# First row group's masks, tables and matmuls moved ahead of the fast/general branch, with the general path's f2 operand rebuilt

A Trainium2 kernel in raw Bass, reviewed for correctness before it was run.

## The reference

~~~python
import numpy as np
import jax
import jax.numpy as jnp
def _softmax(x, axis=-1):
    return jax.nn.softmax(x, axis=axis)
def _gelu(x):
    return jax.nn.gelu(x, approximate=True)
def _silu(x):
    return jax.nn.silu(x)
def _sigmoid(x):
    return jax.nn.sigmoid(x)
def _layernorm(x, axis=-1, eps=1e-05):
    m = jnp.mean(x, axis=axis, keepdims=True)
    v = jnp.var(x, axis=axis, keepdims=True)
    return (x - m) / jnp.sqrt(v + eps)
def _scatter_add(tgt, idx, src, axis=0):
    return tgt.at[idx].add(src)
def _segment_sum(src, seg, n):
    return jax.ops.segment_sum(src, seg, n)
kernel_name = 'mk_adj_resnorm_d1_adj_r2_b0c785'
def setup_inputs(seed: int=0):
    np.random.seed(seed)
    _w = jnp.asarray
    def _rec_inputs():
        import jax
        import jax.numpy as jnp
        _gk = jax.random.key(seed)
        x = -0.0005207 + 1.001 * jax.random.normal(jax.random.fold_in(_gk, 1), (4096, 128), jnp.float32)
        _a = jax.random.bernoulli(jax.random.fold_in(_gk, 2), 0.00390625, (4096, 4096))
        _a = jnp.logical_or(_a, jnp.swapaxes(_a, -1, -2))
        _a = jnp.logical_or(_a, jnp.eye(4096, dtype=bool))
        adj = _a.astype(jnp.int32)
        return (x, adj)
    x, adj = _rec_inputs()
    def _L0_gnn_setup():
        import jax, jax.numpy as jnp
        import numpy as np
        N = 4096
        IN_CH = 128
        HID = 128
        NEG_INF = -1000000000.0
        key = jax.random.key(seed)
        ks = jax.random.split(key, 7)
        inlayer = jax.random.normal(ks[0], (N, IN_CH), dtype=jnp.float32)
        adj_mat = jax.random.randint(ks[1], (N, N), 0, 2, dtype=jnp.int32)
        s0 = (6.0 / (IN_CH + HID)) ** 0.5
        s1 = (6.0 / (HID + 1)) ** 0.5
        W = jax.random.uniform(ks[2], (HID, IN_CH), jnp.float32, -s0, s0)
        w1 = jax.random.uniform(ks[3], (1, HID), jnp.float32, -s1, s1)
        b1 = jax.random.uniform(ks[4], (1,), jnp.float32, -s1, s1)
        w2 = jax.random.uniform(ks[5], (1, HID), jnp.float32, -s1, s1)
        b2 = jax.random.uniform(ks[6], (1,), jnp.float32, -s1, s1)
        return {'inlayer': inlayer, 'adj_mat': adj_mat, 'W': W, 'w1': w1, 'b1': b1, 'w2': w2, 'b2': b2}
    _L0_gnn_all = _L0_gnn_setup()
    _L0_gnn_in = {k: v for k, v in _L0_gnn_all.items() if k in ('W', 'w1', 'b1', 'w2', 'b2')}
    del _L0_gnn_all
    return {'x': x, 'adj': adj, 'L0_gnn_W': _L0_gnn_in['W'], 'L0_gnn_w1': _L0_gnn_in['w1'], 'L0_gnn_b1': _L0_gnn_in['b1'], 'L0_gnn_w2': _L0_gnn_in['w2'], 'L0_gnn_b2': _L0_gnn_in['b2']}
def reference(x, adj, L0_gnn_W, L0_gnn_w1, L0_gnn_b1, L0_gnn_w2, L0_gnn_b2):
    import jax
    import jax.numpy as jnp
    def _L0_gnn_ref(inlayer, adj_mat, W, w1, b1, w2, b2):
        import jax, jax.numpy as jnp
        import numpy as np
        N = 4096
        IN_CH = 128
        HID = 128
        NEG_INF = -1000000000.0
        in_fts = W @ inlayer.T
        f1 = (w1 @ in_fts).T + b1
        f2 = (w2 @ in_fts).T + b2
        logits = f1 + f2.T
        bias_mat = jnp.where(adj_mat > 0, 0.0, NEG_INF).astype(logits.dtype)
        coefs = jax.nn.softmax(jax.nn.leaky_relu(logits) + bias_mat, axis=-1)
        vals = coefs @ inlayer
        return vals
    x = _layernorm(x + _L0_gnn_ref(x, adj, L0_gnn_W, L0_gnn_w1, L0_gnn_b1, L0_gnn_w2, L0_gnn_b2), axis=-1)
    return x
_drawn_inputs = setup_inputs
def setup_inputs(seed=0):
    import zlib
    import numpy as np
    out = dict(_drawn_inputs(seed))
    spreads = {}
    factors = {}
    for name, (base, spread) in spreads.items():
        noise = np.random.default_rng([zlib.crc32(name.encode()), seed]).standard_normal(out[name].shape)
        drawn = base * np.exp(spread * noise) if base else spread * noise
        out[name] = jnp.asarray(drawn.astype(out[name].dtype))
    for name, factor in factors.items():
        out[name] = (out[name] * factor).astype(out[name].dtype)
    return out
~~~

## The kernel before

This version passed the check below.

Parts that the change does not touch are left out, as marked.

~~~python
from contextlib import ExitStack
import concourse.bass as bass
from concourse import mybir
ALU = mybir.AluOpType
ACT = mybir.ActivationFunctionType
F32 = mybir.dt.float32
F16 = mybir.dt.float16
FP8 = mybir.dt.float8e5
I32 = mybir.dt.int32
U32 = mybir.dt.uint32
U8 = mybir.dt.uint8
I8 = mybir.dt.int8
AX_X = mybir.AxisListType.X
P = 128
SQ = 32
NEG_SLOPE = 0.01
NEG_INF = 1.0e9
EPS = 1.0e-5
SCALE = 1024.0
PAT_MIN = 2.0 ** -14
F2_SPAN = 17.0
F_ABS = 31.0
X_MAX = 30.0
X_MIN = 2.0 ** -6
def gat_kernel(nc, x, adj, W, w1, b1, w2, b2, out):
    N, D = x.shape
    NT = N // P
    QT = 4
    NQ = NT // QT
    A = P // SQ
    JA = N // A
    KB = 4
    NB = JA // (SQ * KB)
    NK = NB * KB
    G = P // SQ
    DV = D + 1
    XG = KB
    NXG = NK // XG
    BCH = 4
    CN = NK // BCH
    PW = 2 * P
    QW = QT * P
# ... lines 43 to 48 left out
    with ExitStack() as ctx:
        def sb(name, shape, dt):
            return ctx.enter_context(nc.sbuf_tensor(name, shape, dt))
        def sem(name):
            return ctx.enter_context(nc.semaphore(name))
# ... lines 54 to 119 left out
        ps = ctx.enter_context(nc.psum_tensor("ps", [P, 8, 512], F32))
# ... lines 121 to 170 left out
        y_done = sem("y_done")
        bn_step = sem("bn_step")
        mv_ready = sem("mv_ready")
        rstd_ready = sem("rstd_ready")
        out_ready = sem("out_ready")
        last_step = sem("last_step")
        last_ready = sem("last_ready")
        last_var_ready = sem("last_var_ready")
        last_rstd_ready = sem("last_rstd_ready")
        last_stored = sem("last_stored")
        out_stored = [sem(f"out_stored{i}") for i in range(2)]
        g_adj_in = sem("g_adj_in")
        g_f2_made = sem("g_f2_made")
        g_f2_ready = sem("g_f2_ready")
        g_step = sem("g_step")
        g_max_ready = sem("g_max_ready")
        g_exp_ready = sem("g_exp_ready")
        g_turned = sem("g_turned")
        g_pt_ready = sem("g_pt_ready")
        g_sum_made = sem("g_sum_made")
        g_out_ready = sem("g_out_ready")
        g_rstd = sem("g_rstd")
        g_stored = sem("g_stored")
        flag_ready = sem("flag_ready")
        steps_begun = {e.engine: sem(f"steps_begun_{n}") for n, e in
# ... lines 196 to 202 left out
        def fast(eng):
            eng.wait_ge(flag_ready, 1)
            return eng.value_load(flag[0:1, 0:1], min_val=0, max_val=1)
        def apart(eng):
            eng.sem_inc(steps_begun[eng.engine], 1)
        @block.sync
        def _(sp):
            sp.dma_start(wsb[:, :], W).then_inc(w_in, 16)
            for h in range(BCH):
                two = slice(h * NB // BCH, (h + 1) * NB // BCH)
                for a in range(A):
                    sp.dma_start(xl[a * SQ:(a + 1) * SQ, :].rearrange("r (b n) -> r b n", b=NB)[:, two],
                                 x_cols[a][:, two]).then_inc(xl_in[h], 16)
            def load_adj(t, slot):
                for a in range(A):
                    dst = nat[a * SQ:(a + 1) * SQ, slot, :].rearrange("s (g c) -> s g c", g=G)
                    sp.dma_start(dst, adj_v[t, a]).then_inc(nat_in[slot], 16)
            load_adj(0, 0)
            load_adj(1, 1)
            sp.dma_start(xn[:, :, :], x_rows).then_inc(xn_in, 16)
            go = fast(sp)
            with sp.If(go):
# ... lines 225 to 249 left out
            with sp.Else():
# ... lines 251 to 261 left out
                store_rows(NT - 1)
                sp.wait_ge(g_stored, 16 * NT)
            sp.nop()
        @block.gpsimd
        def _(pool):
            pool.memset(ident[:, :], 0.0).then_inc(ident_zero, 1)
            pool.memset(ones[:, :], 1.0)
            pool.memset(mhalf[:, :], -0.5)
# ... lines 270 to 284 left out
            with pool.If(go):
                PSTEPS = 6
                def quad(q, s):
# ... lines 288 to 291 left out
                    pool.tensor_tensor(ntot[:, :, :], post[:, s, 0, :, 0:DV], post[:, s, 0, :, DV:2 * DV],
                                       ALU.add).then_inc(sums_added, 1)
                    pool.wait_ge(rec_step, 3 * q + 3)
                    pool.wait_ge(xsum_ready, 1)
                    pool.tensor_tensor(isox[:, :, :], xsum[:, None, :].to_broadcast([P, QT, DV]),
                                       iso[:, :, None].to_broadcast([P, QT, DV]),
                                       ALU.mult).then_inc(pool_step, 1)
                    pool.wait_ge(pool_step, PSTEPS * q + 2)
                    pool.tensor_tensor(ntot[:, :, :], ntot[:, :, :], isox[:, :, :], ALU.add).then_inc(pool_step, 1)
                    pool.wait_ge(pool_step, PSTEPS * q + 3)
                    if not isinstance(q, int):
                        pool.wait_ge(out_stored[s], 8 * (q - s))
                    pool.tensor_tensor(ybt[:, s], ntot[:, :, 0:D],
                                       rec[:, :, None].to_broadcast([P, QT, D]),
                                       ALU.mult).then_inc(pool_step, 1)
                    pool.wait_ge(pool_step, PSTEPS * q + 4)
                    pool.wait_ge(xn_in, 16)
                    pool.tensor_tensor(ybt[:, s], ybt[:, s], xn[:, bass.ds(QT * q, QT), :],
                                       ALU.add).then_inc(y_done, 1)
                    pool.wait_ge(mv_ready, q + 1)
                    apart(pool)
                    pool.tensor_scalar(vpe[:, :], mv[:, s, :, 1], EPS, None, ALU.add).then_inc(pool_step, 1)
                    pool.wait_ge(pool_step, PSTEPS * q + 5)
                    pool.tensor_tensor(rstd[:, s], vpe[:, :], mhalf[:, :], ALU.pow).then_inc(rstd_ready, 1)
# ... lines 316 to 319 left out
                    pool.tensor_tensor(ybt[:, s], ybt[:, s], rstd[:, s, :, None].to_broadcast([P, QT, D]),
                                       ALU.mult).then_inc(out_ready, 1)
                quad(0, 0)
                quad(1, 1)
# ... lines 324 to 331 left out
            with pool.Else():
                with pool.Fori(0, NT) as t:
                    pool.wait_ge(mv_ready, t + 1)
                    apart(pool)
                    pool.tensor_scalar(vpe[:, 0:1], mv[:, 0, 0, 1:2], EPS, None, ALU.add).then_inc(pool_step, 1)
                    pool.wait_ge(pool_step, t + 1)
                    pool.tensor_tensor(rstd[:, 0, 0:1], vpe[:, 0:1], mhalf[:, 0:1], ALU.pow).then_inc(g_rstd, 1)
            pool.nop()
        @block.scalar
        def _(act):
            act.dma_start(w12[:, 0:1], w1.rearrange("o h -> h o")).then_inc(w12_in, 16)
            act.dma_start(w12[:, 1:2], w2.rearrange("o h -> h o")).then_inc(w12_in, 16)
            act.dma_start(b12[:, 0:1], b1.partition_broadcast(P)).then_inc(b12_in, 16)
            act.dma_start(b12[:, 1:2], b2.partition_broadcast(P)).then_inc(b12_in, 16)
            def signs(q, s, b0, b1):
                for b in range(b0, b1):
                    for k in range(KB):
                        n = b * KB + k
                        ins = act.activation(sgn_b[s][:, b, :, k], f1b[:, bass.ds(q * QW, QW)], ACT.Sign,
                                             bias=nf2l[:, n:n + 1], scale=-1.0)
                    ins.then_inc(sign_ready, 1)
            def spread_out(b):
                act.wait_ge(f1_made, b + 1)
                act.activation(f1b[:, :].rearrange("p (a b r k) -> p b k a r", a=A, b=NB, r=SQ)[:, b],
                               ps[:, 4 + b % 2, :].rearrange("p (k a r) -> p k a r", k=KB, a=A), ACT.Identity,
                               bias=b12[:, 0:1]).then_inc(f1b_ready, 1)
            def split_x(i):
                m, h = i // BCH, i % BCH
                act.wait_ge(y_ready, i + 1)
                act.activation(btv[m][:, h * CN:(h + 1) * CN, 0:DV], ybuf[:, h], ACT.Copy).then_inc(hi_ready, 1)
            act.wait_ge(consts_ready, 1)
            act.activation(ac[:, 0, 0:1], ones[:, 0:1], ACT.Copy)
            for b in range(NXG):
                if b < NXG // 2:
                    act.wait_ge(x_turned, b + 1)
                    act.activation(xT[:, b * 512:(b + 1) * 512], ps[:, b % 4, :], ACT.Copy).then_inc(xT_ready[0], 1)
                if b == 1:
                    act.wait_ge(b12_in, 32)
                if b:
                    spread_out(b - 1)
                if b == QT:
                    act.wait_ge(f1b_ready, QT)
                    act.wait_ge(nf2l_ready, 1)
                    signs(0, 0, 0, 1)
                if b == QT + 1:
                    act.wait_ge(nF2_ready, 1)
                    act.activation(be[:, :], f2l[:, :], ACT.Exp, bias=nF2[:, 0:1]).then_inc(exp_ready, 1)
                    act.activation(de[:, :], f2l[:, :], ACT.Exp, scale=NEG_SLOPE).then_inc(exp_ready, 1)
            spread_out(NXG - 1)
            for i in range(BCH):
                signs(0, 0, i + 1, i + 2)
                split_x(i)
            go = fast(act)
            with act.If(go):
                for i in range(BCH, 2 * BCH):
                    if i + 1 < NB:
                        signs(0, 0, i + 1, i + 2)
                    split_x(i)
                act.wait_ge(ea_ready, 1)
                act.activation(ac[:, :, :], ea[:, :, :], ACT.Exp).then_inc(rows_ready, 1)
                act.wait_ge(rows_ready, 1)
                def evacuate(q, s, c):
                    act.wait_ge(sums_made, QT * q + c + 1)
                    if c == 0 and not (isinstance(q, int) and q < 2):
                        act.wait_ge(sums_added, q - 1)
                    for m in range(2):
                        ins = act.activation(post[:, s, m, c, :], ps[:, 2 * (c % 2) + m, 0:2 * DV], ACT.Copy,
                                             scale=ac[:, m, bass.ds(QT * q + c, 1)])
                    ins.then_inc(sums_out, 1)
                def quad(q, s, more=True):
                    for c, (b0, b1) in enumerate(((0, 3), (3, 6), (6, 8), (8, 8))):
                        if more and b1 > b0:
                            if c == 0:
                                if not (isinstance(q, int) and q == 0):
                                    act.wait_ge(minus_ready, 2 * q)
                            signs(q + 1, 1 - s, b0, b1)
                        evacuate(q, s, c)
# ... lines 409 to 423 left out
        def _(dve):
            dve.wait_ge(w12_in, 32)
            dve.wait_ge(consts_ready, 1)
            for m in range(2):
                dve.tensor_scalar(wbc[:, m, :], ones[:, :], w12[:, m:m + 1], None, ALU.mult).then_inc(wbc_ready, 1)
            dve.wait_ge(v_made, 1)
            dve.tensor_copy(vsb[:, :, :].rearrange("p m n -> p (m n)"), ps[:, 6, 0:3 * P]).then_inc(vsb_ready, 1)
            def spread_stats(j):
                dve.wait_ge(stat_turned, j + 1)
                dve.tensor_reduce(stmax[:, j:j + 1], ps[0:2, 7, (1 + j) * P:(2 + j) * P], AX_X,
                                  ALU.max).then_inc(stmax_ready, 1)
                dve.wait_ge(stmax_ready, j + 1)
                dve.tensor_scalar(stdiag[:, 2 * j:2 * j + 2], ident[0:2, 0:2], stmax[:, j:j + 1], None,
                                  ALU.mult).then_inc(diag_ready, 1)
                dve.wait_ge(gst_made, j + 1)
                dve.tensor_copy(gst[:, 2 * j:2 * j + 2], ps[:, 7, 64 + 2 * j:66 + 2 * j]).then_inc(gst_ready, 1)
                dve.wait_ge(gst_ready, j + 1)
            def scale_x(i):
                m, h = i // BCH, i % BCH
                part = slice(h * CN, (h + 1) * CN)
                if i >= BCH:
                    dve.wait_ge(table_ready, i - BCH + 1)
                dve.tensor_copy(ybuf[:, h, :, D], cs[:, m, part])
                dve.tensor_tensor(ybuf[:, h, :, 0:D], xl_chunk(h),
                                  cs[:, m, part, None].to_broadcast([P, CN, D]),
                                  ALU.mult).then_inc(y_ready, 1)
            def edge_bytes(u, c):
                dve.wait_ge(nat_in[c], 16 * A * (u + 1))
                apart(dve)
                dve.tensor_scalar(mnt[:, 0, c * NK * P:(c + 1) * NK * P].bitcast(FP8), nat[:, c, :], 0,
                                  None, ALU.is_gt, saturate=False).then_inc(cast_done, 1)
            def turn_words(u, c):
                dve.wait_ge(cast_done, 2 * u + c + 1)
                dve.transpose(mt_w[:, :, c * P:(c + 1) * P].rearrange("p b (g s) -> p g b s", g=G),
                              mn_w[:, c * NK * SQ:(c + 1) * NK * SQ].rearrange("p (g b r) -> p g b r", g=G, b=NB)
                              ).then_inc(turn_done, 1)
            def xv_product(h):
                dve.wait_ge(xl_in[h], 16 * A)
                dve.tensor_tensor(xv_chunk(h), xl_chunk(h), v2_rows, ALU.mult).then_inc(xv_dve, 1)
            def f2_sum(h):
                dve.wait_ge(xv_pool if h % 2 else xv_dve, h // 2 + 1)
                dve.tensor_reduce(f2raw[:, h * CN:(h + 1) * CN], xv_chunk(h), AX_X, ALU.add).then_inc(f2raw_ready, 1)
            def xT_out(b):
                dve.wait_ge(x_turned, b + 1)
                dve.tensor_copy(xT[:, b * 512:(b + 1) * 512], ps[:, b % 4, :]).then_inc(xT_ready[1], 1)
            def x_largest(h):
                dve.wait_ge(xl_in[h], 16 * A)
                dve.tensor_reduce(xmax[:, h:h + 1], xl_chunk(h).rearrange("p n d -> p (n d)"), AX_X, ALU.max,
                                  apply_absolute_value=True).then_inc(xmax_ready, 1)
            dve.wait_ge(vsb_ready, 1)
            xv_product(0)
# ... lines 475 to 480 left out
            f2_sum(3)
            dve.wait_ge(f2raw_ready, BCH)
            dve.wait_ge(b12_in, 32)
            dve.tensor_scalar(nf2l[:, :], f2raw[:, :], b12[:, 1:2], -1.0, ALU.add, ALU.mult).then_inc(nf2l_ready, 1)
            dve.tensor_scalar(f2l[:, :], f2raw[:, :], b12[:, 1:2], None, ALU.add).then_inc(f2l_ready, 1)
            dve.wait_ge(f2l_ready, 1)
            dve.tensor_reduce(stat[:, 0:1], f2l[:, :], AX_X, ALU.max)
            dve.tensor_reduce(stat[:, 1:2], f2l[:, :], AX_X, ALU.min, negate=True).then_inc(stat_ready, 1)
            xT_out(5)
            spread_stats(0)
            dve.tensor_scalar(nF2[:, :], gst[:, 0:1], -1.0, None, ALU.mult).then_inc(nF2_ready, 1)
            xT_out(6)
            xT_out(7)
            dve.wait_ge(exp_ready, 1)
            dve.tensor_scalar(p2[:, :].bitcast(I32), be[:, :].bitcast(I32), 0x7F800000, None,
                              ALU.bitwise_and).then_inc(tab_step, 1)
            dve.wait_ge(tab_step, 1)
            dve.tensor_scalar(p2[:, :], p2[:, :], PAT_MIN, None, ALU.max).then_inc(tab_step, 1)
            dve.wait_ge(tab_step, 2)
            dve.tensor_copy(pat[:, :], p2[:, :], saturate=False)
            dve.reciprocal(rp[:, :], p2[:, :]).then_inc(tab_step, 1)
            dve.wait_ge(tab_step, 3)
            dve.scalar_tensor_tensor(out=cs[:, 0, :], in0=be[:, :], scalar=SCALE, in1=rp[:, :],
                                     op0=ALU.mult, op1=ALU.mult).then_inc(tab_step, 1)
            dve.wait_ge(exp_ready, 2)
            dve.tensor_scalar(cs[:, 1, :], de[:, :], SCALE, None, ALU.mult).then_inc(tab_step, 1)
            dve.wait_ge(tab_step, 5)
            scale_x(0)
            for h in range(1, BCH):
                x_largest(h)
            scale_x(1)
            dve.wait_ge(f1n_made, 1)
            dve.tensor_copy(f1n[:, :], ps[:, 6, 0:NT]).then_inc(f1n_ready, 1)
            edge_bytes(0, 0)
            dve.wait_ge(f1n_ready, 1)
            dve.tensor_reduce(stat[:, 2:3], f1n[:, :], AX_X, ALU.max, apply_absolute_value=True)
            dve.wait_ge(xmax_ready, BCH)
            dve.tensor_reduce(stat[:, 3:4], xmax[:, :], AX_X, ALU.max).then_inc(stat_ready, 1)
            spread_stats(1)
            dve.tensor_tensor(rng[:, 0:1], gst[:, 0:1], gst[:, 1:2], ALU.add).then_inc(rng_step, 1)
            dve.scalar_tensor_tensor(out=rng[:, 1:2], in0=gst[:, 0:1], scalar=gst[:, 1:2], in1=gst[:, 2:3],
                                     op0=ALU.max, op1=ALU.add).then_inc(rng_step, 1)
            dve.wait_ge(rng_step, 2)
            dve.tensor_scalar(rng[:, 2:3], rng[:, 0:1], F2_SPAN, None, ALU.is_le).then_inc(rng_step, 1)
            dve.wait_ge(rng_step, 3)
            dve.scalar_tensor_tensor(out=rng[:, 3:4], in0=rng[:, 1:2], scalar=F_ABS, in1=rng[:, 2:3],
                                     op0=ALU.is_le, op1=ALU.mult).then_inc(rng_step, 1)
            dve.wait_ge(rng_step, 4)
            dve.scalar_tensor_tensor(out=rng[:, 0:1], in0=gst[:, 3:4], scalar=X_MAX, in1=rng[:, 3:4],
                                     op0=ALU.is_le, op1=ALU.mult).then_inc(rng_step, 1)
            dve.wait_ge(rng_step, 5)
            dve.scalar_tensor_tensor(out=flag[:, :], in0=gst[:, 3:4], scalar=X_MIN, in1=rng[:, 0:1],
                                     op0=ALU.is_ge, op1=ALU.mult).then_inc(flag_ready, 1)
            turn_words(0, 0)
            scale_x(2)
            scale_x(3)
            dve.wait_ge(xsum_made, 1)
            dve.tensor_reduce(xsum[:, 0:D], ps[:, 4, :].rearrange("p (k d) -> p d k", d=D), AX_X,
                              ALU.add).then_inc(xsum_ready, 1)
            dve.tensor_scalar(gsum[:, :], f1n[:, :], gst[:, 0:1], None, ALU.add).then_inc(tab_step, 1)
            edge_bytes(0, 1)
            dve.wait_ge(tab_step, 6)
            dve.scalar_tensor_tensor(out=mrow[:, :], in0=gsum[:, :], scalar=NEG_SLOPE, in1=gsum[:, :],
                                     op0=ALU.mult, op1=ALU.max).then_inc(tab_step, 1)
            turn_words(0, 1)
            go = fast(dve)
            with dve.If(go):
                dve.wait_ge(tab_step, 7)
                dve.tensor_tensor(ea[:, 0, :], gsum[:, :], mrow[:, :], ALU.subtract)
                dve.scalar_tensor_tensor(out=ea[:, 1, :], in0=f1n[:, :], scalar=NEG_SLOPE, in1=mrow[:, :],
                                         op0=ALU.mult, op1=ALU.subtract).then_inc(ea_ready, 1)
                def plus(q, s, h, blocks):
                    for b in blocks:
                        dve.wait_ge(sign_ready, NB * q + b + 1)
                        ins = dve.scalar_tensor_tensor(out=mask_w[h][0][:, b, :],
                                                       in0=sgn_w[s][:, b, h * PW:(h + 1) * PW],
                                                       scalar=pat[:, :].bitcast(U32)[:, b:b + 1],
                                                       in1=mt_w[:, b, :], op0=ALU.bitwise_and,
                                                       op1=ALU.bitwise_and)
                    return ins
                def minus(s, h):
                    dve.scalar_tensor_tensor(out=mask_w[h][1][:, :, :], in0=sgn_w[s][:, :, h * PW:(h + 1) * PW],
                                             scalar=0xFFFFFFFF, in1=mt_w[:, :, :], op0=ALU.bitwise_xor,
                                             op1=ALU.bitwise_and).then_inc(minus_ready, 1)
                def pair(u, q, s, h, between=None):
                    edge_bytes(u, 0)
                    edge_bytes(u, 1)
                    turn_words(u, 0)
                    turn_words(u, 1)
                    if between:
                        between()
                    dve.wait_ge(turn_done, 2 * u + 2)
                    if not (isinstance(u, int) and u < 2):
                        dve.wait_ge(sums_made, 2 * u - 2)
                    plus(q, s, h, range(NB)).then_inc(plus_ready, 1)
                    minus(s, h)
                def weights(q, s):
                    dve.wait_ge(sums_added, q + 1)
                    dve.tensor_scalar(iso[:, :], ntot[:, :, D], 0.0, None, ALU.is_equal).then_inc(rec_step, 1)
                    dve.wait_ge(rec_step, 3 * q + 1)
                    dve.scalar_tensor_tensor(out=den[:, :], in0=iso[:, :], scalar=float(N), in1=ntot[:, :, D],
                                             op0=ALU.mult, op1=ALU.add).then_inc(rec_step, 1)
                    dve.wait_ge(rec_step, 3 * q + 2)
                    dve.reciprocal(rec[:, :], den[:, :]).then_inc(rec_step, 1)
                def moments(q, s):
                    dve.wait_ge(y_done, q + 1)
                    for c in range(QT):
                        dve.bn_stats(bns[:, s, c, :], ybt[:, s, c, :]).then_inc(bn_step, 1)
                    dve.wait_ge(bn_step, QT * (q + 1))
                    apart(dve)
                    for c in range(QT):
                        ins = dve.bn_aggr(mv[:, s, c, :], bns[:, s, c, :])
                    ins.then_inc(mv_ready, 1)
                def quad(q, s):
                    pair(2 * q, q, s, 0)
                    weights(q - 2, s)
                    pair(2 * q + 1, q, s, 1, between=lambda: moments(q - 2, s))
                scale_x(BCH)
                dve.wait_ge(turn_done, 2)
                plus(0, 0, 0, range(NB // 2))
                scale_x(BCH + 1)
                plus(0, 0, 0, range(NB // 2, NB)).then_inc(plus_ready, 1)
                scale_x(BCH + 2)
                minus(0, 0)
                scale_x(BCH + 3)
                dve.wait_ge(y_ready, 2 * BCH)
                pair(1, 0, 0, 1)
                pair(2, 1, 1, 0)
                pair(3, 1, 1, 1)
                with dve.Fori(1, NQ // 2) as turn:
                    quad(2 * turn, 0)
                    quad(2 * turn + 1, 1)
                q, s = NQ - 1, 1
                TAIL = 8
                def finish(c):
                    t = QT * q + c
                    done = TAIL * c
                    def step(ins):
                        nonlocal done
                        done += 1
                        ins.then_inc(last_step, 1)
                        dve.wait_ge(last_step, done)
                    dve.wait_ge(sums_out, t + 1)
                    step(dve.tensor_tensor(post[:, s, 0, c], post[:, s, 0, c], post[:, s, 1, c], ALU.add))
                    step(dve.tensor_tensor(post[:, s, 1, c, 0:DV], post[:, s, 0, c, 0:DV],
# ... lines 626 to 637 left out
                    dve.tensor_scalar(vpe_l[:, c:c + 1], mv[:, s, c, 1:2], EPS, None,
                                      ALU.add).then_inc(last_var_ready, 1)
                def normalise(c):
                    dve.wait_ge(last_rstd_ready, c + 1)
                    dve.tensor_scalar(ybt[:, s, c], ybt[:, s, c], mv[:, s, c, 0:1], rstd[:, s, c:c + 1],
                                      ALU.subtract, ALU.mult).then_inc(last_ready, 1)
                finish(0)
                weights(NQ - 2, 0)
                finish(1)
                moments(NQ - 2, 0)
                finish(2)
                for c in range(QT - 1):
                    normalise(c)
                finish(QT - 1)
                normalise(QT - 1)
            with dve.Else():
                f2r = bt[:, 0].bitcast(F32)[:, 0:N]
                z = bt[:, 1].bitcast(F32)[:, 0:N]
                s_nat = sgn[:, 0].bitcast(F32)
                pT = sgn[:, 1].bitcast(F32)
                for g in range(NXG):
                    dve.wait_ge(g_f2_made, g + 1)
                    dve.tensor_scalar(f2r.rearrange("p (a b r k) -> p b k a r", a=A, b=NB, r=SQ)[:, g],
                                      ps[:, g % 2, :].rearrange("p (k a r) -> p k a r", k=KB, a=A),
                                      b12[:, 1:2], None, ALU.add).then_inc(g_f2_ready, 1)
                dve.wait_ge(g_f2_ready, NXG)
                dve.wait_ge(xn_in, 16)
                STEPS = 7
                with dve.Fori(0, NT) as t:
                    dve.tensor_scalar(z, f2r, f1n[:, bass.ds(t, 1)], None, ALU.add).then_inc(g_step, 1)
                    dve.wait_ge(g_step, STEPS * t + 1)
                    dve.scalar_tensor_tensor(out=z, in0=z, scalar=NEG_SLOPE, in1=z, op0=ALU.mult,
                                             op1=ALU.max).then_inc(g_step, 1)
                    dve.wait_ge(g_adj_in, 16 * (t + 1))
                    dve.tensor_scalar(s_nat, nat[:, 0, :], 0, 1.0, ALU.is_gt, ALU.subtract).then_inc(g_step, 1)
                    dve.wait_ge(g_step, STEPS * t + 3)
                    dve.scalar_tensor_tensor(out=s_nat, in0=s_nat, scalar=NEG_INF, in1=z, op0=ALU.mult,
                                             op1=ALU.add).then_inc(g_step, 1)
                    dve.wait_ge(g_step, STEPS * t + 4)
                    dve.tensor_reduce(gnmax[:, 0:1], s_nat, AX_X, ALU.max, negate=True).then_inc(g_max_ready, 1)
                    for g in range(NXG):
                        dve.wait_ge(g_turned, NXG * t + g + 1)
                        dve.tensor_copy(pT[:, g * 512:(g + 1) * 512], ps[:, g % 2, :]).then_inc(g_pt_ready, 1)
                    dve.reciprocal(rec[:, 0:1], gden[:, 0:1]).then_inc(g_step, 1)
                    dve.wait_ge(g_step, STEPS * t + 5)
                    dve.wait_ge(g_sum_made, t + 1)
                    dve.scalar_tensor_tensor(out=ybt[:, 0, 0, :], in0=ps[:, 2, 0:D], scalar=rec[:, 0:1],
                                             in1=xn[:, bass.ds(t, 1), :].rearrange("p o d -> p (o d)"),
                                             op0=ALU.mult, op1=ALU.add).then_inc(g_step, 1)
                    dve.wait_ge(g_step, STEPS * t + 6)
                    dve.bn_stats(bns[:, 0, 0, :], ybt[:, 0, 0, :]).then_inc(g_step, 1)
# ... lines 689 to 693 left out
                    dve.tensor_scalar(ybt[:, 1, 0, :], ybt[:, 0, 0, :], mv[:, 0, 0, 0:1], rstd[:, 0, 0:1],
                                      ALU.subtract, ALU.mult).then_inc(g_out_ready, 1)
            dve.nop()
        @block.tensor
        def _(pe):
            pe.wait_ge(w_in, 16)
            for m in range(2):
                pe.wait_ge(wbc_ready, m + 1)
                pe.matmul(ps[:, 6, m * P:(m + 1) * P], wsb[:, :], wbc[:, m, :], start=True, stop=True)
            pe.matmul(ps[:, 6, 2 * P:3 * P], wbc[:, 1, :], wsb[:, :], start=True, stop=True).then_inc(v_made, 1)
            def spread_f1(b):
                half = b // (NXG // 2)
                pe.wait_ge(xT_ready[half], b - half * NXG // 2 + 1)
                if b >= 2:
                    pe.wait_ge(f1b_ready, b - 1)
                pe.matmul(ps[:, 4 + b % 2, :], vsb[:, 0, :], xT[:, b * 512:(b + 1) * 512],
                          start=True, stop=True).then_inc(f1_made, 1)
            def turn_stats(j):
                pe.wait_ge(stat_ready, j + 1)
                pe.transpose(ps[0:2, 7, (1 + j) * P:(2 + j) * P], stat[:, 2 * j:2 * j + 2],
                             ident[:, :]).then_inc(stat_turned, 1)
            def widen_stats(j):
                pe.wait_ge(diag_ready, j + 1)
                pe.matmul(ps[:, 7, 64 + 2 * j:66 + 2 * j], ones[0:2, :], stdiag[:, 2 * j:2 * j + 2],
                          start=True, stop=True).then_inc(gst_made, 1)
            for b in range(NXG):
                pe.wait_ge(xl_in[b * BCH // NB], 16 * A)
                if b == 0:
                    pe.wait_ge(consts_ready, 1)
                if b >= 4:
                    pe.wait_ge(xT_ready[0], b - 3)
                for k in range(KB):
                    n = b * KB + k
                    ins = pe.transpose(ps[:, b % 4, k * P:(k + 1) * P], xl[:, n * D:(n + 1) * D], ident[:, :])
                ins.then_inc(x_turned, 1)
                if b == 1:
                    pe.wait_ge(vsb_ready, 1)
# ... lines 731 to 735 left out
            spread_f1(NXG - 1)
            pe.wait_ge(f1b_ready, NXG)
            for t in range(NT):
                ins = pe.transpose(ps[:, 6, t:t + 1], f1b[0:1, t * P:(t + 1) * P], ident[0:1, 0:1])
            ins.then_inc(f1n_made, 1)
            def sum_rows(b):
                pe.matmul(ps[:, 4, :], ones[:, :], xl[:, b * 512:(b + 1) * 512], start=(b == 0),
                          stop=False)
            sum_rows(0)
            sum_rows(1)
            turn_stats(1)
            sum_rows(2)
            widen_stats(1)
            for b in range(3, NXG - 1):
                sum_rows(b)
            pe.matmul(ps[:, 4, :], ones[:, :], xl[:, (NXG - 1) * 512:NXG * 512], start=False,
                      stop=True).then_inc(xsum_made, 1)
            go = fast(pe)
            with pe.If(go):
                def pair(u, slot, first=False):
                    for c in range(2):
                        if not (isinstance(u, int) and u == 0):
                            pe.wait_ge(sums_out, 2 * u + c - 1)
                            apart(pe)
                        for m, ready in enumerate((plus_ready, minus_ready)):
                            if c == 0:
                                pe.wait_ge(ready, u + 1)
                                apart(pe)
                            for n in range(NK):
                                if first and c == 0 and n % CN == 0:
                                    pe.wait_ge(table_ready, m * BCH + n // CN + 1)
                                ins = pe.matmul(ps[:, 2 * c + m, 0:2 * DV],
                                                mask_f[slot][m][:, n // KB, n % KB, c * P:(c + 1) * P],
                                                btv[m][:, n, :], start=(n == 0), stop=(n == NK - 1))
                        ins.then_inc(sums_made, 1)
                pair(0, 0, first=True)
                pair(1, 1)
                with pe.Fori(1, NT // 4) as turn:
                    pair(2 * turn, 0)
                    pair(2 * turn + 1, 1)
            with pe.Else():
                for g in range(NXG):
                    if g >= 2:
                        pe.wait_ge(g_f2_ready, g - 1)
                    pe.matmul(ps[:, g % 2, :], vsb[:, 1, :], xT[:, g * 512:(g + 1) * 512],
                              start=True, stop=True).then_inc(g_f2_made, 1)
                pe.wait_ge(g_f2_ready, NXG)
                P_nat = sgn[:, 0].bitcast(F32)
                pT = sgn[:, 1].bitcast(F32)
                with pe.Fori(0, NT) as t:
                    pe.wait_ge(g_exp_ready, t + 1)
                    for g in range(NXG):
                        if g >= 2:
                            pe.wait_ge(g_pt_ready, NXG * t + g - 1)
                        for c in range(XG):
                            j = g * XG + c
                            ins = pe.transpose(ps[:, g % 2, c * P:(c + 1) * P], P_nat[:, j * P:(j + 1) * P],
                                               ident[:, :])
                        ins.then_inc(g_turned, 1)
                    pe.wait_ge(g_pt_ready, NXG * t + NXG)
                    for j in range(NT):
                        ins = pe.matmul(ps[:, 2, 0:D], pT[:, j * P:(j + 1) * P], xn[:, j, :],
                                        start=(j == 0), stop=(j == NT - 1))
                    ins.then_inc(g_sum_made, 1)
            pe.nop()
_INS = ["x", "adj", "L0_gnn_W", "L0_gnn_w1", "L0_gnn_b1", "L0_gnn_w2", "L0_gnn_b2"]
def kernel(**inputs):
# ... lines 803 to 807 left out
    for name in _INS:
        a = np.ascontiguousarray(inputs[name])
        arrays[f"in_{name}"] = a
        args.append(nc.dram_tensor(f"in_{name}", a.shape, mybir.dt.from_np(a.dtype), kind="ExternalInput").ap())
    out = nc.dram_tensor("out", inputs["x"].shape, F32, kind="ExternalOutput").ap()
# ... lines 813 to 816 left out
~~~

## The change

The change starts the first group of masked matmuls before the engines learn which path to take, so that TensorE works while the range statistics and the flag are still being computed. The remaining table chunks, the remaining sign blocks and the masks of group 0 move ahead of the branch, interleaved with edge casts and word transposes on VectorE. Because the early masks now appear to occupy the memory of `xT`, the general path rebuilds each 512-column piece from `xn` through PSUM bank 3. Two new semaphores, `g_xT_made` and `g_xT_ready`, order that rebuild.

~~~diff
--- before.py
+++ after.py
@@ -179,8 +179,10 @@
         last_rstd_ready = sem("last_rstd_ready")
         last_stored = sem("last_stored")
         out_stored = [sem(f"out_stored{i}") for i in range(2)]
         g_adj_in = sem("g_adj_in")
+        g_xT_made = sem("g_xT_made")
+        g_xT_ready = sem("g_xT_ready")
         g_f2_made = sem("g_f2_made")
         g_f2_ready = sem("g_f2_ready")
         g_step = sem("g_step")
         g_max_ready = sem("g_max_ready")
@@ -377,17 +379,14 @@
                     act.wait_ge(nF2_ready, 1)
                     act.activation(be[:, :], f2l[:, :], ACT.Exp, bias=nF2[:, 0:1]).then_inc(exp_ready, 1)
                     act.activation(de[:, :], f2l[:, :], ACT.Exp, scale=NEG_SLOPE).then_inc(exp_ready, 1)
             spread_out(NXG - 1)
-            for i in range(BCH):
-                signs(0, 0, i + 1, i + 2)
+            for i in range(2 * BCH):
+                if i + 1 < NB:
+                    signs(0, 0, i + 1, i + 2)
                 split_x(i)
             go = fast(act)
             with act.If(go):
-                for i in range(BCH, 2 * BCH):
-                    if i + 1 < NB:
-                        signs(0, 0, i + 1, i + 2)
-                    split_x(i)
                 act.wait_ge(ea_ready, 1)
                 act.activation(ac[:, :, :], ea[:, :, :], ACT.Exp).then_inc(rows_ready, 1)
                 act.wait_ge(rows_ready, 1)
                 def evacuate(q, s, c):
@@ -456,8 +455,21 @@
                 dve.wait_ge(cast_done, 2 * u + c + 1)
                 dve.transpose(mt_w[:, :, c * P:(c + 1) * P].rearrange("p b (g s) -> p g b s", g=G),
                               mn_w[:, c * NK * SQ:(c + 1) * NK * SQ].rearrange("p (g b r) -> p g b r", g=G, b=NB)
                               ).then_inc(turn_done, 1)
+            def plus(q, s, h, blocks):
+                for b in blocks:
+                    dve.wait_ge(sign_ready, NB * q + b + 1)
+                    ins = dve.scalar_tensor_tensor(out=mask_w[h][0][:, b, :],
+                                                   in0=sgn_w[s][:, b, h * PW:(h + 1) * PW],
+                                                   scalar=pat[:, :].bitcast(U32)[:, b:b + 1],
+                                                   in1=mt_w[:, b, :], op0=ALU.bitwise_and,
+                                                   op1=ALU.bitwise_and)
+                return ins
+            def minus(s, h):
+                dve.scalar_tensor_tensor(out=mask_w[h][1][:, :, :], in0=sgn_w[s][:, :, h * PW:(h + 1) * PW],
+                                         scalar=0xFFFFFFFF, in1=mt_w[:, :, :], op0=ALU.bitwise_xor,
+                                         op1=ALU.bitwise_and).then_inc(minus_ready, 1)
             def xv_product(h):
                 dve.wait_ge(xl_in[h], 16 * A)
                 dve.tensor_tensor(xv_chunk(h), xl_chunk(h), v2_rows, ALU.mult).then_inc(xv_dve, 1)
             def f2_sum(h):
@@ -505,18 +517,28 @@
             dve.wait_ge(exp_ready, 2)
             dve.tensor_scalar(cs[:, 1, :], de[:, :], SCALE, None, ALU.mult).then_inc(tab_step, 1)
             dve.wait_ge(tab_step, 5)
             scale_x(0)
+            edge_bytes(0, 0)
+            scale_x(1)
+            turn_words(0, 0)
+            scale_x(2)
+            edge_bytes(0, 1)
+            turn_words(0, 1)
+            scale_x(3)
+            dve.wait_ge(turn_done, 2)
+            dve.wait_ge(f1_made, NXG)
+            plus(0, 0, 0, range(NB // 2))
+            dve.wait_ge(f1n_made, 1)
+            dve.tensor_copy(f1n[:, :], ps[:, 6, 0:NT]).then_inc(f1n_ready, 1)
             for h in range(1, BCH):
                 x_largest(h)
-            scale_x(1)
-            dve.wait_ge(f1n_made, 1)
-            dve.tensor_copy(f1n[:, :], ps[:, 6, 0:NT]).then_inc(f1n_ready, 1)
-            edge_bytes(0, 0)
             dve.wait_ge(f1n_ready, 1)
             dve.tensor_reduce(stat[:, 2:3], f1n[:, :], AX_X, ALU.max, apply_absolute_value=True)
             dve.wait_ge(xmax_ready, BCH)
             dve.tensor_reduce(stat[:, 3:4], xmax[:, :], AX_X, ALU.max).then_inc(stat_ready, 1)
+            scale_x(4)
+            plus(0, 0, 0, range(NB // 2, NB)).then_inc(plus_ready, 1)
             spread_stats(1)
             dve.tensor_tensor(rng[:, 0:1], gst[:, 0:1], gst[:, 1:2], ALU.add).then_inc(rng_step, 1)
             dve.scalar_tensor_tensor(out=rng[:, 1:2], in0=gst[:, 0:1], scalar=gst[:, 1:2], in1=gst[:, 2:3],
                                      op0=ALU.max, op1=ALU.add).then_inc(rng_step, 1)
@@ -530,39 +552,26 @@
                                      op0=ALU.is_le, op1=ALU.mult).then_inc(rng_step, 1)
             dve.wait_ge(rng_step, 5)
             dve.scalar_tensor_tensor(out=flag[:, :], in0=gst[:, 3:4], scalar=X_MIN, in1=rng[:, 0:1],
                                      op0=ALU.is_ge, op1=ALU.mult).then_inc(flag_ready, 1)
-            turn_words(0, 0)
-            scale_x(2)
-            scale_x(3)
+            scale_x(5)
+            minus(0, 0)
+            scale_x(6)
             dve.wait_ge(xsum_made, 1)
             dve.tensor_reduce(xsum[:, 0:D], ps[:, 4, :].rearrange("p (k d) -> p d k", d=D), AX_X,
                               ALU.add).then_inc(xsum_ready, 1)
-            dve.tensor_scalar(gsum[:, :], f1n[:, :], gst[:, 0:1], None, ALU.add).then_inc(tab_step, 1)
-            edge_bytes(0, 1)
-            dve.wait_ge(tab_step, 6)
-            dve.scalar_tensor_tensor(out=mrow[:, :], in0=gsum[:, :], scalar=NEG_SLOPE, in1=gsum[:, :],
-                                     op0=ALU.mult, op1=ALU.max).then_inc(tab_step, 1)
-            turn_words(0, 1)
+            scale_x(7)
+            dve.wait_ge(y_ready, 2 * BCH)
             go = fast(dve)
             with dve.If(go):
+                dve.tensor_scalar(gsum[:, :], f1n[:, :], gst[:, 0:1], None, ALU.add).then_inc(tab_step, 1)
+                dve.wait_ge(tab_step, 6)
+                dve.scalar_tensor_tensor(out=mrow[:, :], in0=gsum[:, :], scalar=NEG_SLOPE, in1=gsum[:, :],
+                                         op0=ALU.mult, op1=ALU.max).then_inc(tab_step, 1)
                 dve.wait_ge(tab_step, 7)
                 dve.tensor_tensor(ea[:, 0, :], gsum[:, :], mrow[:, :], ALU.subtract)
                 dve.scalar_tensor_tensor(out=ea[:, 1, :], in0=f1n[:, :], scalar=NEG_SLOPE, in1=mrow[:, :],
                                          op0=ALU.mult, op1=ALU.subtract).then_inc(ea_ready, 1)
-                def plus(q, s, h, blocks):
-                    for b in blocks:
-                        dve.wait_ge(sign_ready, NB * q + b + 1)
-                        ins = dve.scalar_tensor_tensor(out=mask_w[h][0][:, b, :],
-                                                       in0=sgn_w[s][:, b, h * PW:(h + 1) * PW],
-                                                       scalar=pat[:, :].bitcast(U32)[:, b:b + 1],
-                                                       in1=mt_w[:, b, :], op0=ALU.bitwise_and,
-                                                       op1=ALU.bitwise_and)
-                    return ins
-                def minus(s, h):
-                    dve.scalar_tensor_tensor(out=mask_w[h][1][:, :, :], in0=sgn_w[s][:, :, h * PW:(h + 1) * PW],
-                                             scalar=0xFFFFFFFF, in1=mt_w[:, :, :], op0=ALU.bitwise_xor,
-                                             op1=ALU.bitwise_and).then_inc(minus_ready, 1)
                 def pair(u, q, s, h, between=None):
                     edge_bytes(u, 0)
                     edge_bytes(u, 1)
                     turn_words(u, 0)
@@ -594,17 +603,8 @@
                 def quad(q, s):
                     pair(2 * q, q, s, 0)
                     weights(q - 2, s)
                     pair(2 * q + 1, q, s, 1, between=lambda: moments(q - 2, s))
-                scale_x(BCH)
-                dve.wait_ge(turn_done, 2)
-                plus(0, 0, 0, range(NB // 2))
-                scale_x(BCH + 1)
-                plus(0, 0, 0, range(NB // 2, NB)).then_inc(plus_ready, 1)
-                scale_x(BCH + 2)
-                minus(0, 0)
-                scale_x(BCH + 3)
-                dve.wait_ge(y_ready, 2 * BCH)
                 pair(1, 0, 0, 1)
                 pair(2, 1, 1, 0)
                 pair(3, 1, 1, 1)
                 with dve.Fori(1, NQ // 2) as turn:
@@ -654,13 +654,15 @@
                 f2r = bt[:, 0].bitcast(F32)[:, 0:N]
                 z = bt[:, 1].bitcast(F32)[:, 0:N]
                 s_nat = sgn[:, 0].bitcast(F32)
                 pT = sgn[:, 1].bitcast(F32)
+                dve.wait_ge(table_ready, 2 * BCH)
                 for g in range(NXG):
+                    dve.wait_ge(g_xT_made, g + 1)
+                    dve.tensor_copy(xT[:, 0:512], ps[:, 3, :]).then_inc(g_xT_ready, 1)
                     dve.wait_ge(g_f2_made, g + 1)
-                    dve.tensor_scalar(f2r.rearrange("p (a b r k) -> p b k a r", a=A, b=NB, r=SQ)[:, g],
-                                      ps[:, g % 2, :].rearrange("p (k a r) -> p k a r", k=KB, a=A),
-                                      b12[:, 1:2], None, ALU.add).then_inc(g_f2_ready, 1)
+                    dve.tensor_scalar(f2r[:, g * 512:(g + 1) * 512], ps[:, g % 2, :], b12[:, 1:2], None,
+                                      ALU.add).then_inc(g_f2_ready, 1)
                 dve.wait_ge(g_f2_ready, NXG)
                 dve.wait_ge(xn_in, 16)
                 STEPS = 7
                 with dve.Fori(0, NT) as t:
@@ -749,37 +751,41 @@
             for b in range(3, NXG - 1):
                 sum_rows(b)
             pe.matmul(ps[:, 4, :], ones[:, :], xl[:, (NXG - 1) * 512:NXG * 512], start=False,
                       stop=True).then_inc(xsum_made, 1)
+            def pair(u, slot, first=False):
+                for c in range(2):
+                    if not (isinstance(u, int) and u == 0):
+                        pe.wait_ge(sums_out, 2 * u + c - 1)
+                        apart(pe)
+                    for m, ready in enumerate((plus_ready, minus_ready)):
+                        if c == 0:
+                            pe.wait_ge(ready, u + 1)
+                            apart(pe)
+                        for n in range(NK):
+                            if first and c == 0 and n % CN == 0:
+                                pe.wait_ge(table_ready, m * BCH + n // CN + 1)
+                            ins = pe.matmul(ps[:, 2 * c + m, 0:2 * DV],
+                                            mask_f[slot][m][:, n // KB, n % KB, c * P:(c + 1) * P],
+                                            btv[m][:, n, :], start=(n == 0), stop=(n == NK - 1))
+                    ins.then_inc(sums_made, 1)
+            pair(0, 0, first=True)
             go = fast(pe)
             with pe.If(go):
-                def pair(u, slot, first=False):
-                    for c in range(2):
-                        if not (isinstance(u, int) and u == 0):
-                            pe.wait_ge(sums_out, 2 * u + c - 1)
-                            apart(pe)
-                        for m, ready in enumerate((plus_ready, minus_ready)):
-                            if c == 0:
-                                pe.wait_ge(ready, u + 1)
-                                apart(pe)
-                            for n in range(NK):
-                                if first and c == 0 and n % CN == 0:
-                                    pe.wait_ge(table_ready, m * BCH + n // CN + 1)
-                                ins = pe.matmul(ps[:, 2 * c + m, 0:2 * DV],
-                                                mask_f[slot][m][:, n // KB, n % KB, c * P:(c + 1) * P],
-                                                btv[m][:, n, :], start=(n == 0), stop=(n == NK - 1))
-                        ins.then_inc(sums_made, 1)
-                pair(0, 0, first=True)
                 pair(1, 1)
                 with pe.Fori(1, NT // 4) as turn:
                     pair(2 * turn, 0)
                     pair(2 * turn + 1, 1)
             with pe.Else():
                 for g in range(NXG):
+                    pe.wait_ge(xn_in, 16)
+                    for c in range(XG):
+                        ins = pe.transpose(ps[:, 3, c * P:(c + 1) * P], xn[:, g * XG + c, :], ident[:, :])
+                    ins.then_inc(g_xT_made, 1)
+                    pe.wait_ge(g_xT_ready, g + 1)
                     if g >= 2:
                         pe.wait_ge(g_f2_ready, g - 1)
-                    pe.matmul(ps[:, g % 2, :], vsb[:, 1, :], xT[:, g * 512:(g + 1) * 512],
-                              start=True, stop=True).then_inc(g_f2_made, 1)
+                    pe.matmul(ps[:, g % 2, :], vsb[:, 1, :], xT[:, 0:512], start=True, stop=True).then_inc(g_f2_made, 1)
                 pe.wait_ge(g_f2_ready, NXG)
                 P_nat = sgn[:, 0].bitcast(F32)
                 pT = sgn[:, 1].bitcast(F32)
                 with pe.Fori(0, NT) as t:
~~~

## The check

The check is the build for the chip, then a run in the instruction-level simulator with its race detector on. The run must end, and the outputs must be finite and agree with the reference within bounds. The ways it can end:

A. it passes
B. a data race: two accesses to the same memory (SBUF, PSUM or DRAM) that nothing orders, a PSUM bank conflict among them
C. a semaphore race: a wait that different increments can meet, or an increment or clear that is not ordered with a wait and can change what the wait sees
D. deadlock or hang: instructions wait on each other for ever, whether the build finds the cycle, the simulator stops, or the run times out
E. NaN or inf turns up in an output or on the way
F. wrong values: finite, but they differ from the reference by more than the check allows
G. a read of memory that was never written or still holds another tile's data, or an access out of bounds
H. the build refuses the kernel: no space, an operand or instruction that the hardware rules do not allow, or a check of the builder such as low-precision accumulation
I. the chip stops the program with an error

## The review, before the run

The drawn inputs should take the fast path: f2 has a standard deviation near 1.4, so its span is near 10 against `F2_SPAN = 17.0`. The shared prologue runs on either path and is where the order changed most. The constants are NB = 8, BCH = 4, NXG = 8, CN = 8.

**ScalarE against VectorE in the prologue (least trusted).** ScalarE now runs `for i in range(2 * BCH)`: `signs(0, 0, i + 1, i + 2)` while `i + 1 < NB`, then `split_x(i)`. The latter begins with `act.wait_ge(y_ready, i + 1)`. Block 0 was signed earlier, at `b == QT`, and each block adds one to `sign_ready`.

- i=0..3 sign blocks 1..4 and need y_ready 1..4.
- i=4 signs block 5 (`sign_ready` 6), then needs y_ready 5.
- i=5 signs block 6 (`sign_ready` 7), then needs y_ready 6.
- i=6 signs block 7 (`sign_ready` 8), reached only after y_ready 6.

VectorE runs `scale_x(0)` to `scale_x(3)`, the first half of `plus`, the f1n copy, the maxima and `scale_x(4)`. It then runs `plus(0, 0, 0, range(NB // 2, NB))`. Each `scale_x` adds one to `y_ready`, which therefore stands at 5.

Inside `plus`, `dve.wait_ge(sign_ready, NB * q + b + 1)` asks for 5, 6, 7 and 8. The first three are met. For b=7 it needs 8, but ScalarE has stopped at 7 inside `split_x(5)`, waiting for `y_ready` 6. The sixth increment comes from `scale_x(5)`, which VectorE issues only after this `plus`, `spread_stats(1)` and the flag. Each engine waits on the other.

The old order ran `scale_x(BCH + 1)` before the second `plus`, so `y_ready` was 6, exactly enough. The new order has one chunk too few there. No other code shown raises `y_ready` or `sign_ready` at this stage. The other engines follow: `plus_ready` stays 0, so TensorE stops in `pair(0, 0, first=True)`, and `flag_ready` stays 0, so SP stops too.

**First half of `plus`.** It needs `sign_ready` 4, reached at i=2 with `y_ready` 2. Four chunks are scaled by then, so it is safe.

**`xT` and mask memory.** `dve.wait_ge(f1_made, NXG)` puts every `spread_f1` read before the first mask write. The edge casts and word transposes write `mnt`, and the first four chunks write `ybuf`, so none of those overlaps it.

**`ybuf` reuse.** `scale_x(i)` for i >= 4 waits for `table_ready` i-3, so the earlier chunk's readers have finished.

**Edge bytes.** `cast_done` and `turn_done` still reach 2 in the prologue, with `turn_words` waiting for each cast.

**PSUM banks 0 to 3.** `spread_f1` waits on both `xT_ready` semaphores, and `plus_ready` follows VectorE's `xT_out(7)`. The early `pair` therefore finds these banks already read.

**General path.** `g_xT_made` follows `pair(0)` on in-order TensorE, so `f2r` in `bt[:, 0]` is written after the table has been read. Bank 3 and `xT[:, 0:512]` alternate correctly: TensorE waits `g_xT_ready` g+1 before its matmul, and VectorE waits `g_f2_made` g+1 before the next copy. The index order is natural on both sides because `xn` supplies the rows. `table_ready` 8 depends on unseen GpSimd lines, but the drawn inputs should not take this path.

**Numerics and legality.** `gsum`, `mrow`, `plus`, `minus` and `pair` keep their operands. The rebuild uses the same fp32 transpose form as before. Two extra semaphores should fit.

Nothing before the stall looks unordered, so a race report ahead of it is unlikely. The hang would have to be broken by an increment in lines not shown.

A 3%, B 2%, C 1%, D 92%, E 0%, F 1%, G 0%, H 1%, I 0%.

Forecast: D

## The result

The version deadlocked.

~~~text
DeadlockException: Deadlock detected!
simulate(): machine quiescent with 51 timeline(s) still parked — deadlock:
  core 0 I-1271: parked on SemWait { wait: SyncWait { sync_type: semaphore, id: 145, ant_name: Some("sign_ready"), wait_mode: sem_ge_imm, wait_value: Some(8), wait_reg: None }, receive_overhead_ns: 7 }
  core 0 I-1273: parked on DeviceAcquire { device: Engine { engine: DVE, component: WAIT_STAGE }, role: OTHER, parts: DeviceParts { mask: 65535, mode: 0 } }
  core 0 I-1275: parked on DeviceAcquire { device: Engine { engine: DVE, component: WAIT_STAGE }, role: OTHER, parts: DeviceParts { mask: 65535, mode: 0 } }
  core 0 I-1277: parked on DeviceAcquire { device: Engine { engine: DVE, component: WAIT_STAGE }, role: OTHER, parts: DeviceParts { mask: 65535, mode: 0 } }
  core 0 I-1279: parked on DeviceAcquire { device: Engine { engine: DVE, component: WAIT_STAGE }, role: OTHER, parts: DeviceParts { mask: 65535, mode: 0 } }
  core 0 I-1280: parked on DeviceAcquire { device: Engine { engine: DVE, component: WAIT_STAGE }, role: OTHER, parts: DeviceParts { mask: 65535, mode: 0 } }
  core 0 I-1282: parked on DeviceAcquire { device: Engine { engine: DVE, component: WAIT_STAGE }, role: OTHER, parts: DeviceParts { mask: 65535, mode: 0 } }
  core 0 I-1284: parked on DeviceAcquire { device: Engine { engine: DVE, component: WAIT_STAGE }, role: OTHER, parts: DeviceParts { mask: 65535, mode: 0 } }
  core 0 I-1286: parked on DeviceAcquire { device: Engine { engine: DVE, component: WAIT_STAGE }, role: OTHER, parts: DeviceParts { mask: 65535, mode: 0 } }
  core 0 I-1292: parked on DeviceAcquire { device: Engine { engine: DVE, component: ISSUE_QUEUE }, role: OTHER, parts: DeviceParts { mask: 65535, mode: 0 } }
  core 0 I-2022: parked on DeviceAcquire { device: Engine { engine: PE, component: WAIT_STAGE }, role: OTHER, parts: DeviceParts { mask: 65535, mode: 0 } }
  core 0 I-2022: parked on SemWait { wait: SyncWait { sync_type: semaphore, id: 129, ant_name: Some("diag_ready"), wait_mode: sem_ge_imm, wait_value: Some(2), wait_reg: None }, receive_overhead_ns: 29 }
  core 0 I-2023: parked on DeviceAcquire { device: Engine { engine: PE, component: WAIT_STAGE }, role: OTHER, parts: DeviceParts { mask: 65535, mode: 0 } }
  core 0 I-2024: parked on DeviceAcquire { device: Engine { engine: PE, component: WAIT_STAGE }, role: OTHER, parts: DeviceParts { mask: 65535, mode: 0 } }
  core 0 I-2025: parked on DeviceAcquire { device: Engine { engine: PE, component: WAIT_STAGE }, role: OTHER, parts: DeviceParts 
~~~

## The repair

A later version passed the same check. Against the failing version:

~~~diff
--- before.py
+++ after.py
@@ -531,35 +531,35 @@
             dve.wait_ge(f1n_made, 1)
             dve.tensor_copy(f1n[:, :], ps[:, 6, 0:NT]).then_inc(f1n_ready, 1)
             for h in range(1, BCH):
                 x_largest(h)
             dve.wait_ge(f1n_ready, 1)
             dve.tensor_reduce(stat[:, 2:3], f1n[:, :], AX_X, ALU.max, apply_absolute_value=True)
             dve.wait_ge(xmax_ready, BCH)
             dve.tensor_reduce(stat[:, 3:4], xmax[:, :], AX_X, ALU.max).then_inc(stat_ready, 1)
             scale_x(4)
+            scale_x(5)
             plus(0, 0, 0, range(NB // 2, NB)).then_inc(plus_ready, 1)
             spread_stats(1)
             dve.tensor_tensor(rng[:, 0:1], gst[:, 0:1], gst[:, 1:2], ALU.add).then_inc(rng_step, 1)
             dve.scalar_tensor_tensor(out=rng[:, 1:2], in0=gst[:, 0:1], scalar=gst[:, 1:2], in1=gst[:, 2:3],
                                      op0=ALU.max, op1=ALU.add).then_inc(rng_step, 1)
             dve.wait_ge(rng_step, 2)
             dve.tensor_scalar(rng[:, 2:3], rng[:, 0:1], F2_SPAN, None, ALU.is_le).then_inc(rng_step, 1)
             dve.wait_ge(rng_step, 3)
             dve.scalar_tensor_tensor(out=rng[:, 3:4], in0=rng[:, 1:2], scalar=F_ABS, in1=rng[:, 2:3],
                                      op0=ALU.is_le, op1=ALU.mult).then_inc(rng_step, 1)
             dve.wait_ge(rng_step, 4)
             dve.scalar_tensor_tensor(out=rng[:, 0:1], in0=gst[:, 3:4], scalar=X_MAX, in1=rng[:, 3:4],
                                      op0=ALU.is_le, op1=ALU.mult).then_inc(rng_step, 1)
             dve.wait_ge(rng_step, 5)
             dve.scalar_tensor_tensor(out=flag[:, :], in0=gst[:, 3:4], scalar=X_MIN, in1=rng[:, 0:1],
                                      op0=ALU.is_ge, op1=ALU.mult).then_inc(flag_ready, 1)
-            scale_x(5)
             minus(0, 0)
             scale_x(6)
             dve.wait_ge(xsum_made, 1)
             dve.tensor_reduce(xsum[:, 0:D], ps[:, 4, :].rearrange("p (k d) -> p d k", d=D), AX_X,
                               ALU.add).then_inc(xsum_ready, 1)
             scale_x(7)
             dve.wait_ge(y_ready, 2 * BCH)
             go = fast(dve)
             with dve.If(go):
~~~

## Which parts matter

Each of these was run through the same check:

- only the part of the repair at lines 540 to 540 (from `plus(0, 0, 0, range(NB // 2, NB)).then_inc(plus_ready, 1)`) of the failing version: failed with a data race ("RaceCondition: Single-core race (core 0) / WRITE(post) without proper synchronization with prior op READ(post) which is Pool instruction #18, but this WRITE is only synchronized with Pool instructions through #14. / Prior Instruction I-449 :  PL TensorTensor wait:S[hi_ready]>=6 out=[dt.float16@bt_set+10449:[[16512, 128], [258, 8], [1, 129]]] in=[dt.float32@post_set+1032:[[4128, 128], [1, 1032]], dt.float16@bt_set+10320:[[16512, 128], [258, 8], [1, 129]]] op=AluOpType.subtract  update:S[table_ready]++1")
- only the part of the repair at lines 556 to 556 (from `scale_x(5)`) of the failing version: deadlocked, as before

## Why

The fault is the position of `scale_x(5)` relative to the second `plus` in the shared VectorE prologue.

**ScalarE, in code order.** `for i in range(2 * BCH)` runs `signs(0, 0, i + 1, i + 2)` and then `split_x(i)`.
- `split_x(i)` opens with `act.wait_ge(y_ready, i + 1)`.
- Block 0 was signed earlier, at `b == QT`. Trips i=0 to i=5 sign blocks 1 to 6, so `sign_ready` reaches 7 on trip i=5.
- `split_x(5)` on the same trip then waits for `y_ready` 6. Block 7, the eighth increment, belongs to trip i=6, after that wait.

**VectorE, in code order.** `scale_x(0)` to `scale_x(4)` raise `y_ready` to 5.
- `plus(0, 0, 0, range(NB // 2, NB))` then waits for `sign_ready` 5, 6, 7 and 8.
- `spread_stats(1)`, the flag arithmetic and `scale_x(5)`, the sixth `y_ready` increment, all come after that `plus`.

VectorE, at b=7, therefore waits for an increment that ScalarE issues only after its own wait for `y_ready` 6. ScalarE waits for an increment that VectorE issues only after passing b=7.

The tool prints the VectorE half: I-1271 parked on `sign_ready` with `wait_value: Some(8)`. The shown part of the message has no ScalarE entry, so that half rests on the code.

TensorE is a follower. It is parked on `diag_ready` 2, the wait in `widen_stats(1)`. `spread_stats(1)` makes that increment, and it stands behind the stuck `plus`.

The version before did not stall because `scale_x(BCH + 1)`, which is chunk 5, stood ahead of the second `plus`. `y_ready` was 6 there.

**The repair** is one move: a `scale_x(5)` inserted before the second `plus`, and the old one removed after the flag. The runs of its parts separate the two lines.
- **Removal alone** still deadlocks, as it must: `y_ready` is still 5 at that `plus`.
- **Insertion alone** gets past the deadlock and ends in a race. The prior read is a Pool subtraction with `wait:S[hi_ready]>=6`. The sixth `hi_ready` increment comes from `split_x(5)`, so ScalarE passed the wait where it had stuck.

The insertion is thus the line that breaks the cycle. It does so by making the sixth increment available before the wait that depends on it, which is a cure and not a silencing. The count is exact: `y_ready` 6 frees `split_x(5)`, trip i=6 signs block 7, and `sign_ready` becomes 8.

The removal keeps chunk 5 from being scaled twice. The Pool read starts at offset 1032 = 8 × 129, which is chunk h=1, and 5 mod 4 = 1. A second `scale_x(5)` waits only for `table_ready` 2, which belongs to trip i=1, while the racing read belongs to i=5. The gap between Pool instructions #14 and #18 is 4 and fits those two trips, if each trip is one instruction. The Pool loop and the placement of `ybuf` in `post` are in lines left out, and the message does not name the writing instruction, so the repeated call is an inference, though a tight one.

Both lines of the repair are needed. The rest of the change passed the check with them in place. No run shown tells whether the drawn inputs entered the general path, so the `xT` rebuild may be untested.

## On a chip

It would hang on the chip too: both waits are ordinary semaphore waits, and the increment that each one lacks stands behind the other wait. The Trainium skill's page "Debugging Trainium Hangs" lists an unsatisfiable set of semaphore waits among the causes of a kernel hang, and the code supplies the cycle; no chip run is shown.

## The review in hindsight

The forecast was right. The step that decided it was counting both semaphores at the same point: `y_ready` at 5 when the second `plus` asks for `sign_ready` 8, and ScalarE stopped at 7 in `split_x(5)`. The comparison with the old order ("`y_ready` was 6, exactly enough") also pointed at the line that the repair moves.

One detail was wrong. The review says "`plus_ready` stays 0, so TensorE stops in `pair(0, 0, first=True)`". The tool shows TensorE parked on `diag_ready` 2, which is earlier, in `widen_stats(1)`. The assumption was that TensorE gets through the statistics before it needs the masks. On VectorE, `spread_stats(1)`, which raises `diag_ready`, now comes after the stuck `plus`. On TensorE, `widen_stats(1)` comes before the early `pair`. Reading the two orders side by side would have shown it. The slip does not affect the verdict.

## What to carry to other kernels

When work on two engines that feed each other is interleaved anew, write down both semaphore values at every wait in the new order. A producer that runs one chunk late is enough to close a cycle, and here the old order had exactly the count it needed. When the cure is to move a call, remove the old call as well: the run with only the insertion scaled a chunk twice, by the best reading of its message, and ended in a race on the reused buffer.
